# A change to a kernel

A Trainium2 kernel in raw Bass. Each change is traced through the code before it is run; then its result is given, and at the end why.

## The inputs

From the reference program:

~~~python
kernel_name = 'mk_conv_seq_d1_conv_nchw1024_r2_447b41'
_drawn_inputs = setup_inputs
def setup_inputs(seed: int=0):
    np.random.seed(seed)
    _w = jnp.asarray
    def _rec_inputs():
        import jax
        import jax.numpy as jnp
        _gk = jax.random.key(seed)
        x = -4.65e-05 + 0.9999 * jax.random.normal(jax.random.fold_in(_gk, 1), (8, 512, 32, 48), jnp.float32)
        return x
    x = _rec_inputs()
    def _L0_conv_setup():
        import jax, jax.numpy as jnp
        import numpy as np
        EPS = 1e-12
        key = jax.random.key(seed)
        k1, k2, k3, k4 = jax.random.split(key, 4)
        B, C, H, W_sp = (8, 512, 32, 48)
        N = 40
        x = jax.random.normal(k1, (B, C, H, W_sp), dtype=jnp.float32)
        centroids = jax.random.normal(k2, (N, C), dtype=jnp.float32)
        W = jax.random.normal(k3, (C, C), dtype=jnp.float32) * 0.02
        b = jax.random.normal(k4, (C,), dtype=jnp.float32) * 0.02
        return {'x': x, 'centroids': centroids, 'W': W, 'b': b}
    _L0_conv_all = _L0_conv_setup()
    _L0_conv_in = {k: v for k, v in _L0_conv_all.items() if k in ('centroids', 'W', 'b')}
    del _L0_conv_all
    return {'x': x, 'L0_conv_centroids': _L0_conv_in['centroids'], 'L0_conv_W': _L0_conv_in['W'], 'L0_conv_b': _L0_conv_in['b']}
def setup_inputs(seed=0):
    import zlib
    import numpy as np
    out = dict(_drawn_inputs(seed))
    spreads = {}
    factors = {}
    for name, (base, spread) in spreads.items():
        noise = np.random.default_rng([zlib.crc32(name.encode()), seed]).standard_normal(out[name].shape)
        drawn = base * np.exp(spread * noise) if base else spread * noise
        out[name] = jnp.asarray(drawn.astype(out[name].dtype))
    for name, factor in factors.items():
        out[name] = (out[name] * factor).astype(out[name].dtype)
    return out
~~~

## The kernel

This version passes the check below. Parts that the changes do not touch are left out, as marked.

~~~python
from contextlib import ExitStack
import numpy as np
import concourse.bass as bass
from concourse import mybir
F32 = mybir.dt.float32
F32R = mybir.dt.float32r
BF16 = mybir.dt.bfloat16
ALU = mybir.AluOpType
ACT = mybir.ActivationFunctionType
AXIS_X = mybir.AxisListType.X
P = 128
BATCH, C, HW, N = 8, 512, 32 * 48, 40
KC = C // P
UNIT = 512
PARTS = HW // UNIT
UNITS = BATCH * PARTS
TILES = UNIT // P
Q = 4
QT = UNIT // Q
BLK = 32
NPAD = 64
HALF = TILES // 2
COPIES = 3
USED = COPIES * N
NK = P
LAG = 2
LOW = P // 2
EPS = 1e-12
TAIL = UNITS - 1 - PARTS
SPLIT = 2
DIRECT = 2
TURNED = (PARTS + 1, PARTS + 2)
def wait(eng, sem, value):
    if value > 0:
        eng.wait_ge(sem, value)
def y_on_vector(g, h):
    return g == 0 or (g >= TAIL and h == 1)
def low_on_vector(g, h):
    return g >= TAIL and h == 1
def made(on_vector, g, h):
    by_vector = sum(on_vector(*divmod(i, 2)) for i in range(2 * g + h + 1))
    return by_vector, 2 * g + h + 1 - by_vector
def split(g):
    return g > 2 * PARTS and g % PARTS < SPLIT
def splits(g):
    return sum(split(i) for i in range(g + 1))
def sum_order(b):
    return (2, 0, 1) if b >= 2 else (0, 1, 2)
def by_vector(g):
    return sum(i not in TURNED for i in range(PARTS, g + 1))
def blocks_loaded(g):
    return sum(i not in TURNED and (g - i) % 2 == 0 for i in range(PARTS, g + 1))
def folded(g):
    return max(0, g + 1 - DIRECT)
def build(nc, x, cent, w, bias, out):
    ctx = ExitStack()
    with ctx:
        def sb(name, shape, dt):
            return ctx.enter_context(nc.sbuf_tensor(name, shape, dt))
        def ps(name, shape):
            return ctx.enter_context(nc.psum_tensor(name, shape, F32))
        def sem(name):
            return ctx.enter_context(nc.semaphore(name))
        X = [sb(f"x{j}", [P, KC, HW], F32) for j in range(2)]
        XS = [sb(f"xs{j}", [P, C // BLK, QT], F32) for j in range(2)]
        XT = sb("xt", [P, PARTS, TILES, C], F32)
        XR = sb("xr", [P, SPLIT, TILES, C], F32)
        Z = [sb(f"z{j}", [P, KC, UNIT], F32) for j in range(2)]
        SQ = sb("sq", [P, 2, UNIT], F32)
        upper_sum = sb("upper_sum", [LOW, UNIT], F32)
        SHL = sb("shl", [P, UNIT], F32R)
        YH = [sb(f"yh{j}", [P, KC, UNIT], F32R) for j in range(2)]
        YL = [sb(f"yl{j}", [P, KC, UNIT], F32R) for j in range(2)]
        WH = sb("wh", [P, KC, C], F32R)
        WL = sb("wl", [P, KC, C], F32R)
        OUT = [sb(f"o{j}", [P, KC, UNIT], F32) for j in range(2)]
# ... lines 77 to 83 left out
        G = sb("g", [NK, C], BF16)
# ... lines 85 to 109 left out
        def mean(b):
            return al[0:NK, :] if b == 0 else fa[0:NK, 0, :]
        def alpha(g):
            return gat[:, 0, :] if g == 1 else al[:, :]
        first_in = [[sem(f"first_in{u}_{k}") for k in range(KC)] for u in range(PARTS)]
        x_in = [[sem(f"x_in{j}_{u}") for u in range(PARTS)] for j in range(2)]
# ... lines 116 to 122 left out
        wT_ps, wh_done, wl_done = sem("wt_ps"), sem("wh_done"), sem("wl_done")
        xp_done, xe_dve, xe_act = sem("xp_done"), sem("xe_dve"), sem("xe_act")
        sims_done, simS_done, simT_done = sem("sims_done"), sem("sims_kept"), sem("simt_done")
        arg_step, oh_done, oh3_done = sem("arg_step"), sem("oh_done"), sem("oh3_done")
        ohP_done, ohT_in, ohT_done = sem("ohp_done"), sem("oht_in"), sem("oht_done")
        tr_done, c_done, cop_done = sem("tr_done"), sem("c_done"), sem("cop_done")
        sumsH_done, sumsL_done = sem("sumsh_done"), sem("sumsl_done")
        rc_step, mean_step, rest_step, g_ready = sem("rc_step"), sem("mean_step"), sem("rest_step"), sem("g_ready")
        gat_done, z_done, sq_done = sem("gat_done"), sem("z_done"), sem("sq_done")
        pair_done, s_done, sh_done, sl_done = sem("pair_done"), sem("s_done"), sem("sh_done"), sem("sl_done")
        rest1_done, rest2_done = sem("rest1_done"), sem("rest2_done")
# ... lines 134 to 143 left out
        def wT(k):
            return (gat[:, 0, :], gat[:, 1, :], main[:, 0, :], main[:, 1, :])[k]
        def span(g):
            return slice(g % PARTS * UNIT, (g % PARTS + 1) * UNIT)
        def pair(h):
            return slice(2 * h, 2 * h + 2)
        def banks(g, h):
            return main if g < DIRECT and h == 1 else gat
        def squares(g, h):
            if g < DIRECT:
                return OUT[g][:, pair(h), :]
            return SQ[:, :, :] if h == 0 else gat[:, :, :]
        def halfword(words, which):
            return words.rearrange("p t c -> p (t c)").bitcast(BF16).rearrange("p (c w) -> p c w", w=2)[:, :, which]
        def plain(g):
            return g < PARTS or g in TURNED
        def wait_onehot(eng, b):
            if b == 0:
                eng.wait_ge(ohT_done, 1)
            else:
                eng.wait_ge(ohT_in, 16 * b)
        def wait_y(eng, g, h):
            by_vector, by_pool = made(y_on_vector, g, h)
            if y_on_vector(g, h):
                eng.wait_ge(y_dve, by_vector)
            else:
                eng.wait_ge(y_pool, by_pool)
        def wait_low(eng, g, h):
            by_vector, by_pool = made(low_on_vector, g, h)
            if low_on_vector(g, h):
                eng.wait_ge(lo_dve, by_vector)
            else:
                eng.wait_ge(lo_pool, by_pool)
        @block.sync
        def _(sp):
            def load_x(g):
                b, u = divmod(g, PARTS)
                if b >= 2:
                    for h in range(2):
                        wait_y(sp, g - 2 * PARTS, h)
                sp.dma_start(X[b % 2][:, :, span(g)], x_rows[b, :, :, span(g)]).then_inc(x_in[b % 2][u], 16)
            def load_xs(g):
                wait(sp, tr_done, by_vector(g - 2))
                for q in range(Q):
                    at = g % PARTS * UNIT + q * QT
                    sp.dma_start(XS[g % 2][q * BLK:(q + 1) * BLK, :, :], x_blocks[g // PARTS, :, :, at:at + QT]
                                 ).then_inc(xs_in[g % 2], 16)
            def transpose_onehot(b):
                sp.wait_ge(oh3_done, b + 1)
                wait(sp, gat_done, 2 * PARTS * (b - 1))
                sp.dma_start_transpose(ohT[b % 2][:, :].rearrange("n (s i) -> n s i", i=P),
                                       oh3[:, :, :].rearrange("p s n -> p (s n)")).then_inc(ohT_in, 16)
            def store(g):
                sp.wait_ge(relu_done, KC * (g + 1))
                sp.dma_start(out_rows[g // PARTS, :, :, span(g)], OUT[g % 2][:, :, :]).then_inc(out_done[g % 2], 16)
            sp.dma_start(craw[column_tiles[0], :], cent).then_inc(c_in[0], 16)
            for u in range(PARTS):
                for k in range(KC):
                    sp.dma_start(X[0][:, k, span(u)], x_rows[0, :, k, span(u)]).then_inc(first_in[u][k], 16)
                    if (u, k) == (0, 1):
                        sp.dma_start(craw[column_tiles[1], :], cent).then_inc(c_in[1], 16)
            sp.dma_start(Wraw[:, :, :], w.rearrange("(k p) c -> p k c", p=P)).then_inc(w_in, 16)
            with nc.allow_non_contiguous_dma(reason="512 bias values, once"):
                sp.dma_start(bcol[:, :], bias.rearrange("(k p) -> p k", p=P)).then_inc(b_in, 16)
            load_x(3)
            load_xs(3)
            load_x(4)
            load_x(5)
            load_xs(6)
            load_xs(7)
            transpose_onehot(1)
            load_x(6)
            load_xs(8)
            load_x(7)
            for g in range(PARTS, UNITS):
                store(g - 3)
                if g + 5 < UNITS:
                    load_x(g + 5)
                if g % PARTS == 1 and g // PARTS + 1 < BATCH:
                    transpose_onehot(g // PARTS + 1)
                if g + 6 < UNITS:
                    load_xs(g + 6)
            store(UNITS - 3)
            store(UNITS - 2)
            g = UNITS - 1
            for o in range(KC):
                sp.wait_ge(relu_done, KC * g + o + 1)
                sp.dma_start(out[BATCH - 1, o * P:(o + 1) * P, span(g)], OUT[g % 2][:, o, :]
                             ).then_inc(out_done[g % 2], 16)
            sp.wait_ge(out_done[1 - g % 2], 16 * (UNITS // 2))
            sp.wait_ge(out_done[g % 2], 16 * (UNITS // 2 - 1 + KC))
        @block.gpsimd
        def _(pool):
# ... lines 237 to 255 left out
            pool.tensor_copy(select[:, :], select0).then_inc(const_done, 1)
            def y_half(g, h):
                if y_on_vector(g, h):
                    return
                pool.wait_ge(za_done, 2 * g + h + 1)
                z = Z[g % 2][:, pair(h), :]
                pool.tensor_tensor(z, z, X[g // PARTS % 2][:, pair(h), span(g)], ALU.add).then_inc(y_pool, 1)
            def low_half(g, h):
                if low_on_vector(g, h):
                    return
                pool.wait_ge(hi_done, 2 * g + h + 1)
                wait(pool, main_done, KC * (g - 1))
                pool.tensor_tensor(YL[g % 2][:, pair(h), :], Z[g % 2][:, pair(h), :],
                                   YH[g % 2][:, pair(h), :].bitcast(F32), ALU.subtract).then_inc(lo_pool, 1)
            def first_rest(g):
                pool.wait_ge(tr_done, by_vector(g))
                xt = XT[:, g % PARTS, :, :]
                pool.tensor_tensor(XR[:, g % PARTS, :, :].rearrange("p t c -> p (t c)"),
                                   xt.rearrange("p t c -> p (t c)"), halfword(xt, 1), ALU.subtract
                                   ).then_inc(rest1_done, 1)
            def add_chunks(g):
                sq = OUT[g]
                pool.wait_ge(sq_done, 2 * g + 2)
                pool.tensor_tensor(sq[:, 0:2, :], sq[:, 0:2, :], sq[:, 2:4, :], ALU.add).then_inc(two_done, 1)
                pool.wait_ge(two_done, g + 1)
                pool.tensor_tensor(sq[:, 0, :], sq[:, 0, :], sq[:, 1, :], ALU.add).then_inc(four_done, 1)
            for g in range(DIRECT):
                add_chunks(g)
            for g in range(UNITS):
                y_half(g, 0)
                y_half(g, 1)
                low_half(g, 0)
                low_half(g, 1)
                if g + 5 < UNITS and split(g + 5):
                    first_rest(g + 5)
        @block.vector
        def _(dve):
            v_ = nc.vector
            def keep_transposed():
                dve.wait_ge(xp_done, 1)
                v_.tensor_copy(XT[:, 0, 0:HALF, :], gat[:, :, :]).then_inc(xe_dve, 1)
            def transpose_half(g, h):
                M = C // BLK
                blocks = slice(h * M // 2, (h + 1) * M // 2)
                if h == 0:
                    dve.wait_ge(xs_in[g % 2], 16 * Q * blocks_loaded(g))
                    dve.wait_ge(c_done, g - PARTS + 1 if g < 3 * PARTS else g // PARTS * PARTS)
                last = v_.transpose(XT[:, g % PARTS, :, :].rearrange("p t (m j) -> p m t j", j=BLK)[:, blocks, :, :],
                                    XS[g % 2][:, blocks, :])
                if h == 1:
                    last.then_inc(tr_done, 1)
            def second_rest(g):
                dve.wait_ge(rest1_done, splits(g))
                xr = XR[:, g % PARTS, :, :]
                v_.tensor_tensor(halfword(xr, 0), xr.rearrange("p t c -> p (t c)"), halfword(xr, 1), ALU.subtract
                                 ).then_inc(rest2_done, 1)
            def best_sims(b):
                dve.wait_ge(simT_done, b + 1)
                wait(dve, oh_done, b)
                v_.tensor_reduce(best[:, :], simT, AXIS_X, ALU.max).then_inc(arg_step, 1)
            def first_best(b):
                shape = [P, PARTS * TILES, N]
                dve.wait_ge(arg_step, 4 * b + 1)
                v_.tensor_tensor(simT, simT, best[:, :].unsqueeze(2).to_broadcast(shape), ALU.is_ge
                                 ).then_inc(arg_step, 1)
                dve.wait_ge(arg_step, 4 * b + 2)
                v_.tensor_tensor(rank[:, :, :], simT, weight[:, :].unsqueeze(1).to_broadcast(shape), ALU.mult
                                 ).then_inc(arg_step, 1)
                dve.wait_ge(arg_step, 4 * b + 3)
                v_.tensor_reduce(first, rank[:, :, :], AXIS_X, ALU.max).then_inc(arg_step, 1)
                dve.wait_ge(arg_step, 4 * b + 4)
                wait(dve, c_done, PARTS * b)
                wait(dve, oh3_done, b)
                v_.tensor_tensor(oh[:, :, 0:N], rank[:, :, :], first.unsqueeze(2).to_broadcast(shape), ALU.is_equal
                                 ).then_inc(oh_done, 1)
            def counts(b):
                dve.wait_ge(ohT_done, b + 1)
                wait(dve, g_ready, b)
                v_.tensor_scalar(count1[:, :], count[:, :], 1.0, None, ALU.max).then_inc(rc_step, 1)
                dve.wait_ge(rc_step, 2 * b + 1)
                v_.reciprocal(rcount[:, :], count1[:, :]).then_inc(rc_step, 1)
            def low_clusters(b):
                dve.wait_ge(sumsH_done, b + 1)
                wait(dve, cop_done, b)
                v_.tensor_tensor(sumsL[:, :], sumP[:, :], sumsH[:, :].bitcast(F32), ALU.subtract
                                 ).then_inc(sumsL_done, 1)
            def rest_of_mean(b):
                dve.wait_ge(mean_step, 2 * b + 2)
                v_.scalar_tensor_tensor(out=mean(b), in0=part[:, :], scalar=below2[:, :], in1=mean(b),
                                        op0=ALU.mult, op1=ALU.add).then_inc(rest_step, 1)
                dve.wait_ge(rest_step, 2 * b + 1)
                v_.tensor_copy(part[:, :], mean(b)).then_inc(rest_step, 1)
            def parts_of_mean(b):
                dve.wait_ge(rest_step, 2 * b + 2)
                wait(dve, gat_done, 2 * PARTS * b)
                v_.scalar_tensor_tensor(out=G[:, :], in0=part[:, :], scalar=below3[:, :], in1=mean(b),
                                        op0=ALU.mult, op1=ALU.add).then_inc(g_ready, 1)
            def delta(g, h):
                dve.wait_ge(gat_done, 2 * g + h + 1)
                if g >= 2:
                    wait_low(dve, g - 2, h)
                v_.tensor_tensor(Z[g % 2][:, pair(h), :], banks(g, h)[:, :, :],
                                 X[g // PARTS % 2][:, pair(h), span(g)], ALU.subtract).then_inc(z_done, 1)
            def add_squares(g):
                upper = squares(g, 1)
                dve.wait_ge(sq_done, 2 * g + 2)
                v_.tensor_tensor(SQ[:, 0, :], SQ[:, 0, :], upper[:, 0, :], ALU.add).then_inc(pair_done, 1)
                v_.tensor_tensor(upper[:, 1, :], SQ[:, 1, :], upper[:, 1, :], ALU.add).then_inc(pair_done, 1)
                dve.wait_ge(pair_done, 2 * folded(g))
                wait(dve, za_done, 2 * g)
                v_.tensor_tensor(al[:, :], SQ[:, 0, :], upper[:, 1, :], ALU.add).then_inc(s_done, 1)
            def fold(g):
                dve.wait_ge(upper_done, folded(g))
                v_.tensor_tensor(al[0:LOW, :], upper_sum[:, :], al[0:LOW, :], ALU.add).then_inc(fold_done, 1)
            def low_sum(g):
                dve.wait_ge(sh_done, folded(g))
                v_.tensor_tensor(SHL[LOW:P, :], al[0:LOW, :], SHL[0:LOW, :].bitcast(F32), ALU.subtract
                                 ).then_inc(sl_done, 1)
            def scale(g, h):
                dve.wait_ge(exp_done, g + 1)
                z = Z[g % 2][:, pair(h), :]
                v_.tensor_tensor(z, z, alpha(g).unsqueeze(1).to_broadcast([P, 2, UNIT]), ALU.mult
                                 ).then_inc(za_done, 1)
            def y_half(g, h):
                if not y_on_vector(g, h):
                    return
                dve.wait_ge(za_done, 2 * g + h + 1)
                z = Z[g % 2][:, pair(h), :]
                v_.tensor_tensor(z, z, X[g // PARTS % 2][:, pair(h), span(g)], ALU.add).then_inc(y_dve, 1)
            def low_half(g, h):
                if not low_on_vector(g, h):
                    return
                dve.wait_ge(hi_done, 2 * g + h + 1)
                wait(dve, main_done, KC * (g - 1))
                v_.tensor_tensor(YL[g % 2][:, pair(h), :], Z[g % 2][:, pair(h), :],
                                 YH[g % 2][:, pair(h), :].bitcast(F32), ALU.subtract).then_inc(lo_dve, 1)
            def low_weights(k):
                dve.wait_ge(wh_done, k + 1)
                v_.tensor_tensor(WL[:, k, :], wT(k), WH[:, k, :].bitcast(F32), ALU.subtract).then_inc(wl_done, 1)
# ... lines 395 to 397 left out
            v_.memset(oh3[:, :, USED:NK], 0.0).then_inc(const_done, 1)
            for n in range(N):
                last = v_.memset(weight[:, n:n + 1], float(NPAD - n))
            last.then_inc(const_done, 1)
            dve.wait_ge(norm_step, 4)
            s = lambda c: cstat[:, c:c + 1]
            v_.tensor_scalar(s(2), s(1), EPS, None, ALU.max).then_inc(norm_step, 1)
            dve.wait_ge(norm_step, 5)
            v_.reciprocal(s(3), s(2)).then_inc(norm_step, 1)
            dve.wait_ge(norm_step, 6)
            v_.scalar_tensor_tensor(out=s(4), in0=s(0), scalar=s(3), in1=s(2),
                                    op0=ALU.mult, op1=ALU.add).then_inc(norm_step, 1)
            dve.wait_ge(norm_step, 7)
            v_.tensor_scalar(s(5), s(4), 0.5, EPS, ALU.mult, ALU.max).then_inc(norm_step, 1)
            dve.wait_ge(norm_step, 8)
            v_.reciprocal(s(6), s(5)).then_inc(norm_step, 1)
            dve.wait_ge(const_done, 7)
            keep_transposed()
            best_sims(0)
            first_best(0)
            low_weights(0)
            low_weights(1)
            low_clusters(0)
            transpose_half(3, 0)
            counts(0)
            low_weights(2)
            rest_of_mean(0)
            parts_of_mean(0)
            low_weights(3)
            for g in range(DIRECT):
                delta(g, 0)
                delta(g, 1)
                if g == 0:
                    transpose_half(3, 1)
            best_sims(1)
            first_best(1)
            scale(0, 0)
            y_half(0, 0)
            scale(0, 1)
            y_half(0, 1)
            transpose_half(6, 0)
            transpose_half(6, 1)
            scale(1, 0)
            scale(1, 1)
            transpose_half(7, 0)
            transpose_half(7, 1)
            counts(1)
            low_clusters(1)
            delta(2, 0)
            delta(2, 1)
            add_squares(2)
            rest_of_mean(1)
            parts_of_mean(1)
            fold(2)
            low_sum(2)
            for g in range(PARTS, UNITS):
                b, p = divmod(g, PARTS)
                beside = b + 1 < BATCH
                delta(g, 0)
                scale(g - 1, 0)
                scale(g - 1, 1)
                delta(g, 1)
                y_half(g - 1, 1)
                if beside and p < 2 and g > PARTS:
                    transpose_half(g + 4, 0)
                if beside and p == 2:
                    low_clusters(b + 1)
                    counts(b + 1)
                add_squares(g)
                if beside and p == 0 and g > PARTS:
                    transpose_half(g + 4, 1)
                fold(g)
                if beside and p == 2:
                    rest_of_mean(b + 1)
                if beside and p == 1:
                    best_sims(b + 1)
                low_sum(g)
                low_half(g - 1, 1)
                if beside and p == 1:
                    first_best(b + 1)
                    transpose_half(g + 4, 1)
                if beside and p == 2:
                    parts_of_mean(b + 1)
                    if g + 4 < UNITS:
                        transpose_half(g + 4, 0)
                        transpose_half(g + 4, 1)
                if g + 3 < UNITS and split(g + 3):
                    second_rest(g + 3)
            g = UNITS - 1
            scale(g, 0)
            scale(g, 1)
            y_half(g, 1)
            low_half(g, 1)
        @block.scalar
        def _(act):
            a_ = nc.scalar
            def keep_transposed(u, half):
                act.wait_ge(xp_done, 2 * u + half + 1)
                a_.activation(XT[:, u, HALF * half:HALF * (half + 1), :], (gat, main)[half][:, :, :],
                              ACT.Copy).then_inc(xe_act, 1)
            def keep_turned(g, half):
                done = PARTS * 2 + 2 * TURNED.index(g) + half + 1
                act.wait_ge(xp_done, done)
                a_.activation(XT[:, g % PARTS, HALF * half:HALF * (half + 1), :], (gat, main)[half][:, :, :],
                              ACT.Copy).then_inc(xe_act, 1)
            def square(g, h):
                act.wait_ge(z_done, 2 * g + h + 1)
                if g < DIRECT:
                    act.wait_ge(wT_ps, KC)
                    act.wait_ge(const_done, 7)
                elif h == 0:
                    wait(act, s_done, folded(g - 1))
                a_.activation(squares(g, h), Z[g % 2][:, pair(h), :], ACT.Square).then_inc(sq_done, 1)
            def move_upper(g):
                act.wait_ge(s_done, folded(g))
                a_.activation(upper_sum[:, :], al[LOW:P, :], ACT.Copy).then_inc(upper_done, 1)
            def high_sum(g):
                act.wait_ge(fold_done, folded(g))
                wait(act, one_done, g)
                a_.activation(SHL[0:LOW, :], al[0:LOW, :], ACT.Copy).then_inc(sh_done, 1)
            def exp(g):
                act.wait_ge(one_done, g + 1)
                a_.activation(alpha(g), alpha(g), ACT.Exp, scale=-1.0 / C).then_inc(exp_done, 1)
            def high_half(g, h):
                wait_y(act, g, h)
                wait(act, main_done, KC * (g - 1))
                a_.activation(YH[g % 2][:, pair(h), :], Z[g % 2][:, pair(h), :], ACT.Copy).then_inc(hi_done, 1)
            def relu(g, o):
                if g < 0:
                    return
                act.wait_ge(main_done, KC * g + o + 1)
                if o == 0:
                    wait(act, out_done[g % 2], 16 * (g // 2))
                a_.activation(OUT[g % 2][:, o, :], main[:, o % 2, :], ACT.Relu, bias=bcol[:, o:o + 1]
                              ).then_inc(relu_done, 1)
            def copy_sims(g):
                b, u = divmod(g, PARTS)
                act.wait_ge(sims_done, g + 1)
                wait(act, simT_done, b)
                dst, src = simS[:, u, :, :].rearrange("p t s -> p (t s)"), simP[u]
                if not plain(g):
                    dst = simS[:, u, :, :].rearrange("p t (q i) -> p q t i", q=Q)
                    src = simP[u].rearrange("p (q t i) -> p q t i", q=Q, t=HALF)
                a_.activation(dst, src, ACT.Copy, scale=cstat[:, 6:7]).then_inc(simS_done, 1)
            def copy_onehot(b):
                act.wait_ge(oh_done, b + 1)
                if b > 0:
                    if b == 1:
                        act.wait_ge(ohP_done, 1)
                    else:
                        act.wait_ge(ohT_in, 16 * (b - 1))
                a_.activation(oh3[:, :, 0:USED].rearrange("p s (r n) -> p s r n", r=COPIES), oh[:, :, 0:N].unsqueeze(2).to_broadcast(
                    [P, PARTS * TILES, COPIES, N]), ACT.Copy).then_inc(oh3_done, 1)
            def evacuate_onehot():
                act.wait_ge(ohP_done, 1)
                a_.activation(ohT[0][:, :], ohP[0:NK, 0:HW], ACT.Copy, accum_out=count[:, :]
                              ).then_inc(ohT_done, 1)
            def count_onehot(b):
                wait_onehot(act, b)
                act.wait_ge(simT_done, b + 1)
                wait(act, g_ready, b)
                a_.activation(simS[:, :, :, :].rearrange("p u t s -> p (u t s)").bitcast(BF16)[0:NK, 0:HW],
                              ohT[b % 2][:, :], ACT.Copy, accum_out=count[:, :]).then_inc(ohT_done, 1)
            def copy_sums(b):
                act.wait_ge(c_done, PARTS * (b + 1))
                wait(act, cop_done, b)
                a_.activation(sumsH[:, :], sumP[:, :], ACT.Copy).then_inc(sumsH_done, 1)
            def scale_means(b):
                act.wait_ge(rc_step, 2 * b + 2)
                act.wait_ge(cop_done, b + 1)
                a_.activation(mean(b), mean(b), ACT.Copy, scale=rcount[:, :]).then_inc(mean_step, 1)
            def high_means(b):
                act.wait_ge(mean_step, 2 * b + 1)
                wait(act, g_ready, b)
                a_.activation(part[:, :], mean(b), ACT.Copy).then_inc(mean_step, 1)
# ... lines 573 to 587 left out
            def high_weights(k):
                act.wait_ge(wT_ps, k + 1)
                a_.activation(WH[:, k, :], wT(k), ACT.Copy).then_inc(wh_done, 1)
            copy_sims(0)
            copy_sims(1)
            keep_transposed(0, 1)
            copy_sims(2)
            keep_transposed(1, 0)
            keep_transposed(1, 1)
            keep_transposed(2, 0)
            keep_transposed(2, 1)
            high_weights(0)
            high_weights(1)
            copy_onehot(0)
            copy_sums(0)
            evacuate_onehot()
            high_weights(2)
            scale_means(0)
            high_means(0)
            high_weights(3)
            act.wait_ge(b_in, 16)
            copy_sims(3)
            copy_sims(4)
            square(0, 0)
            copy_sims(5)
            square(0, 1)
            square(1, 0)
            keep_turned(4, 0)
            keep_turned(4, 1)
            square(1, 1)
            exp(0)
            keep_turned(5, 0)
            keep_turned(5, 1)
            copy_onehot(1)
            high_half(0, 0)
            high_half(0, 1)
            exp(1)
            count_onehot(1)
            high_half(1, 0)
            copy_sums(1)
            relu(0, 0)
            relu(0, 1)
            square(2, 0)
            square(2, 1)
            scale_means(1)
            high_means(1)
            move_upper(2)
            high_half(1, 1)
            relu(0, 2)
            relu(0, 3)
            high_sum(2)
            for g in range(PARTS, UNITS):
                b, p = divmod(g, PARTS)
                beside = b + 1 < BATCH
                if g > PARTS:
                    relu(g - 3, 3)
                    exp(g - 1)
                square(g, 0)
                if beside and p == 2:
                    copy_sums(b + 1)
                    count_onehot(b + 1)
                    high_half(g - 1, 0)
                    square(g, 1)
                    relu(g - 2, 0)
                    high_half(g - 1, 1)
                    scale_means(b + 1)
                    move_upper(g)
                    high_means(b + 1)
                    relu(g - 2, 1)
                    high_sum(g)
                else:
                    relu(g - 2, 0)
                    if g == PARTS:
                        exp(g - 1)
                    square(g, 1)
                    if beside:
                        copy_sims(3 * b + 3 + 2 * p)
                    high_half(g - 1, 0)
                    if beside and p == 0:
                        copy_sims(3 * b + 4)
                    if not beside:
                        relu(g - 2, 1)
                    move_upper(g)
                    if not beside:
                        high_sum(g)
                    if g == PARTS:
                        relu(g - 2, 1)
                    high_half(g - 1, 1)
                    if beside and p == 0 and g > PARTS:
                        relu(g - 2, 1)
                    if beside:
                        high_sum(g)
                    if beside and p == 1:
                        relu(g - 2, 1)
                relu(g - 2, 2)
                if beside and p == 1:
                    copy_onehot(b + 1)
            g = UNITS - 1
            relu(g - 2, 3)
            exp(g)
            relu(g - 1, 0)
            high_half(g, 0)
            relu(g - 1, 1)
            high_half(g, 1)
            relu(g - 1, 2)
            relu(g - 1, 3)
# ... lines 694 to 696 left out
        def _(pe):
            t_ = nc.tensor
            def similarities(g):
                b, u = divmod(g, PARTS)
                if b > 0:
                    pe.wait_ge(x_in[b % 2][u], 16 * ((b + 1) // 2))
                if b == 1:
                    pe.wait_ge(ohT_done, 1)
                wait(pe, g_ready, b if b > 1 else 0)
                if u == 2:
                    pe.wait_ge(simS_done, PARTS * b + 1)
                rows = X[b % 2]
                for k in range(KC):
                    if b == 0:
                        pe.wait_ge(first_in[u][k], 16)
                    for h in range(2):
                        toks = rows[:, k, span(g)]
                        if plain(g):
                            toks = toks.rearrange("p (t h i) -> p t h i", t=HALF, h=2)[:, :, h, :]
                        else:
                            toks = toks.rearrange("p (q t h i) -> p q t h i", q=Q, t=HALF, h=2)[:, :, :, h, :]
                        last = t_.matmul(simP[u][NPAD * h:NPAD * (h + 1), :], cT[:, k, :], toks,
                                         start=(k == 0), stop=(k == KC - 1))
                last.then_inc(sims_done, 1)
            def transpose_sims(b):
                pe.wait_ge(simS_done, PARTS * (b + 1))
                for u in range(PARTS):
                    for t in range(HALF):
                        s = u * HALF + t
                        last = t_.transpose(fa[:, s // 4, (s % 4) * P:(s % 4 + 1) * P], simS[:, u, t, :], ident[:, :])
                last.then_inc(simT_done, 1)
            def slot(u, t):
                return u * TILES + t
            def transpose_onehot():
                pe.wait_ge(oh3_done, 1)
                for s in range(PARTS * TILES):
                    last = t_.transpose(ohP[0:NK, s * P:(s + 1) * P], oh3[:, s, :], identb[:, :])
                last.then_inc(ohP_done, 1)
            def sum_clusters(b, u):
                opens, closes = u == sum_order(b)[0], u == sum_order(b)[-1]
                if opens:
                    pe.wait_ge(oh_done, b + 1)
                    wait(pe, sumsL_done, b)
                if PARTS * b + u in TURNED:
                    pe.wait_ge(xe_act, 5 + 2 * (TURNED.index(PARTS * b + u) + 1))
                elif b > 0:
                    pe.wait_ge(tr_done, by_vector(PARTS * b + u))
                else:
                    pe.wait_ge(xe_dve, 1)
                    pe.wait_ge(xe_act, 2 * u + 1)
                x_parts, onehot = (XT[:, u, :, :].rearrange("p t c -> p (t c)"),), oh[:, :, :]
                if split(PARTS * b + u):
                    pe.wait_ge(oh3_done, b + 1)
                    pe.wait_ge(rest2_done, splits(PARTS * b + u))
                    x_parts = (halfword(XT[:, u, :, :], 1), halfword(XR[:, u, :, :], 1), halfword(XR[:, u, :, :], 0))
                    onehot = oh3[:, :, 0:NPAD]
                for t in range(HALF):
                    for i, x_part in enumerate(x_parts):
                        for h in range(2):
                            tile = HALF * h + t
                            last = t_.matmul(sumP[NPAD * h:NPAD * (h + 1), :], onehot[:, slot(u, tile), :],
                                             x_part[:, tile * C:(tile + 1) * C],
                                             start=(opens and t == 0 and i == 0),
                                             stop=(closes and t == HALF - 1 and i == len(x_parts) - 1))
                last.then_inc(c_done, 1)
            def add_halves(b):
                pe.wait_ge(sumsH_done, b + 1)
                pe.wait_ge(sumsL_done, b + 1)
                rows = select[:, :]
                t_.matmul(mean(b), rows, sumsH[:, :], start=True, stop=False)
                t_.matmul(mean(b), rows, sumsL[:, :], start=False, stop=True).then_inc(cop_done, 1)
            def gather(g, h):
                b = g // PARTS
                pe.wait_ge(g_ready, b + 1)
                wait_onehot(pe, b)
                if g == 0:
                    pe.wait_ge(wl_done, KC // 2 * (h + 1))
                elif g < DIRECT:
                    pe.wait_ge(z_done, 2 * (g - 1) + h + 1)
                elif h == 1:
                    pe.wait_ge(z_done, 2 * g + 1)
                elif g == DIRECT:
                    pe.wait_ge(za_done, 2 * g)
                else:
                    pe.wait_ge(s_done, folded(g - 1))
                toks = ohT[b % 2][:, span(g)]
                if not plain(g):
                    toks = toks.rearrange("n (t q i) -> n q t i", t=TILES, q=Q)
                for j in range(2):
                    k = 2 * h + j
                    last = t_.matmul(banks(g, h)[:, j, :], G[:, k * P:(k + 1) * P], toks, start=True, stop=True)
                last.then_inc(gat_done, 1)
            def sum_squares(g):
                pe.wait_ge(sh_done, folded(g))
                pe.wait_ge(sl_done, folded(g))
                t_.matmul(al[:, :], ones[:, :], SHL[:, :], start=True, stop=True).then_inc(one_done, 1)
            def sum_squares_direct(g):
                pe.wait_ge(four_done, g + 1)
                t_.matmul(alpha(g), ones[:, :].bitcast(F32), OUT[g][:, 0, :], start=True, stop=True
                          ).then_inc(one_done, 1)
            def convolve(g, o, ks=range(KC)):
                if ks[0] == 0:
                    wait(pe, relu_done, KC * g + o - 1)
                rows = slice(o * P, (o + 1) * P)
                for k in ks:
                    if o == 0 and k % 2 == 0:
                        pe.wait_ge(hi_done, 2 * g + k // 2 + 1)
                        wait_low(pe, g, k // 2)
                    t_.matmul(main[:, o % 2, :], WH[:, k, rows], YH[g % 2][:, k, :], start=(k == 0), stop=False)
                    t_.matmul(main[:, o % 2, :], WH[:, k, rows], YL[g % 2][:, k, :], start=False, stop=False)
                    last = t_.matmul(main[:, o % 2, :], WL[:, k, rows], YH[g % 2][:, k, :], start=False,
                                     stop=(k == KC - 1))
                if ks[-1] == KC - 1:
                    last.then_inc(main_done, 1)
            def transpose_x(u, half):
                if (u, half) == (1, 0):
                    pe.wait_ge(xe_dve, 1)
                elif u > 0:
                    pe.wait_ge(xe_act, 2 * (u - 1) + half)
                for t in range(HALF):
                    at = u * UNIT + (HALF * half + t) * P
                    for k in range(KC):
                        last = t_.transpose((gat, main)[half][:, t, k * P:(k + 1) * P], X[0][:, k, at:at + P],
                                            ident[:, :])
                last.then_inc(xp_done, 1)
            def turn(g, half):
                if g == TURNED[0]:
                    pe.wait_ge(z_done, 3 + half)
                else:
                    pe.wait_ge(xe_act, 6 + half)
                for t in range(HALF):
                    at = g % PARTS * UNIT + (HALF * half + t) * P
                    for k in range(KC):
                        last = t_.transpose((gat, main)[half][:, t, k * P:(k + 1) * P], X[1][:, k, at:at + P],
                                            ident[:, :])
                last.then_inc(xp_done, 1)
            def keep_busy(times):
                for _ in range(times):
                    t_.matmul(al[:, 0:P], ones[:, :].bitcast(F32), ones[:, :].bitcast(F32), start=True, stop=True)
            pe.wait_ge(ones_done, 1)
            keep_busy(5)
            pe.wait_ge(ident_done, 5)
            pe.wait_ge(c_in[0], 16)
            for k in range(KC):
                last = t_.transpose(sumP[:, k * N:(k + 1) * N], craw[0:N, k * P:(k + 1) * P], ident[0:N, 0:N])
            last.then_inc(cT_ps, 1)
            keep_busy(2)
            pe.wait_ge(cT_done, 2)
            def transpose_weights(k):
                pe.wait_ge(w_in, 16)
                pe.wait_ge(xe_act, 4 if k < 2 else 5)
                for o in range(KC):
                    last = t_.transpose(wT(k)[:, o * P:(o + 1) * P], Wraw[:, o, k * P:(k + 1) * P], ident[:, :])
                last.then_inc(wT_ps, 1)
            def high_passes(ks):
                for o in range(2):
                    for k in ks:
                        for weights in (WH, WL):
                            t_.matmul(main[:, o, :], weights[:, k, o * P:(o + 1) * P], YH[0][:, k, :],
                                      start=(k == 0 and weights is WH), stop=False)
            similarities(0)
            transpose_x(0, 0)
            similarities(1)
            transpose_x(0, 1)
            similarities(2)
            transpose_x(1, 0)
            transpose_sims(0)
            transpose_x(1, 1)
            transpose_x(2, 0)
            transpose_x(2, 1)
            transpose_weights(0)
            transpose_weights(1)
            pe.wait_ge(const_done, 7)
            sum_clusters(0, 0)
            sum_clusters(0, 1)
            sum_clusters(0, 2)
            transpose_onehot()
            transpose_weights(2)
            add_halves(0)
            transpose_weights(3)
            similarities(3)
            similarities(4)
            gather(0, 0)
            gather(0, 1)
            similarities(5)
            gather(1, 0)
            gather(1, 1)
            transpose_sims(1)
            turn(4, 0)
            turn(4, 1)
            turn(5, 0)
            sum_squares_direct(0)
            turn(5, 1)
            sum_clusters(1, 0)
            sum_clusters(1, 1)
            pe.wait_ge(xe_act, 5 + 2 * len(TURNED))
            pe.wait_ge(hi_done, 1)
            high_passes(range(0, 2))
            sum_squares_direct(1)
            pe.wait_ge(hi_done, 2)
            high_passes(range(2, KC))
            sum_clusters(1, 2)
            wait_low(pe, 0, 0)
            wait_low(pe, 0, 1)
            for o in range(2):
                for k in range(KC):
                    last = t_.matmul(main[:, o, :], WH[:, k, o * P:(o + 1) * P], YL[0][:, k, :],
                                     start=False, stop=(k == KC - 1))
                last.then_inc(main_done, 1)
            gather(2, 0)
            gather(2, 1)
            convolve(0, 2, range(0, 2))
            add_halves(1)
            convolve(0, 2, range(2, KC))
            convolve(0, 3)
            for g in range(PARTS, UNITS):
                b, p = divmod(g, PARTS)
                beside = b + 1 < BATCH
                gather(g, 0)
                if beside and p == 2:
                    for u in sum_order(b + 1):
                        sum_clusters(b + 1, u)
                    gather(g, 1)
                    convolve(g - LAG, 0)
                    add_halves(b + 1)
                else:
                    convolve(g - LAG, 0)
                    if g == PARTS:
                        sum_squares(g - 1)
                    gather(g, 1)
                    if beside and p == 0:
                        similarities(3 * b + 3)
                        similarities(3 * b + 4)
                    if beside and p == 1:
                        similarities(3 * b + 5)
                convolve(g - LAG, 1)
                if beside and p == 1:
                    transpose_sims(b + 1)
                convolve(g - LAG, 2)
                convolve(g - LAG, 3)
                sum_squares(g)
            for g in range(UNITS - LAG, UNITS):
                for o in range(KC):
                    convolve(g, o)
def kernel(x, L0_conv_centroids, L0_conv_W, L0_conv_b):
    import concourse.bacc as bacc
# ... lines 943 to 952 left out
    args = [nc.dram_tensor(n, a.shape, F32, kind="ExternalInput").ap() for n, a in arrays.items()]
    out = nc.dram_tensor("out", (BATCH, C, HW), F32, kind="ExternalOutput").ap()
    build(nc, *args, out)
    got = run_bass_kernel_spmd(nc, [arrays], core_ids=[0])
    return got.results[0]["out"].reshape(shape)
~~~

## The check

Each version is built for the chip and then run in the instruction-level simulator with its race detector on. The run must end, and the outputs must be finite and agree with the reference within bounds. A version can fail by a data race, a semaphore race, a deadlock, NaN or inf, wrong values, a read of memory that it has not written, or a refusal by the build. The simulator fills memory that was never written with NaN and refuses most reads of bytes that still belong to an earlier tile.

## Change 1, to the kernel above

~~~diff
--- before.py
+++ after.py
@@ -34,7 +34,7 @@
     if value > 0:
         eng.wait_ge(sem, value)
 def y_on_vector(g, h):
-    return g == 0 or (g >= TAIL and h == 1)
+    return g == 0 or (g == 1 or g >= TAIL) and h == 1
 def low_on_vector(g, h):
     return g >= TAIL and h == 1
 def made(on_vector, g, h):
@@ -45,7 +45,7 @@
 def splits(g):
     return sum(split(i) for i in range(g + 1))
 def sum_order(b):
-    return (2, 0, 1) if b >= 2 else (0, 1, 2)
+    return (0, 1, 2) if b == 0 else (1, 2, 0) if b == 1 else (2, 0, 1)
 def by_vector(g):
     return sum(i not in TURNED for i in range(PARTS, g + 1))
 def blocks_loaded(g):
@@ -206,9 +206,9 @@
             with nc.allow_non_contiguous_dma(reason="512 bias values, once"):
                 sp.dma_start(bcol[:, :], bias.rearrange("(k p) -> p k", p=P)).then_inc(b_in, 16)
             load_x(3)
-            load_xs(3)
             load_x(4)
             load_x(5)
+            load_xs(3)
             load_xs(6)
             load_xs(7)
             transpose_onehot(1)
@@ -299,7 +299,7 @@
                 blocks = slice(h * M // 2, (h + 1) * M // 2)
                 if h == 0:
                     dve.wait_ge(xs_in[g % 2], 16 * Q * blocks_loaded(g))
-                    dve.wait_ge(c_done, g - PARTS + 1 if g < 3 * PARTS else g // PARTS * PARTS)
+                    dve.wait_ge(c_done, g // PARTS * PARTS)
                 last = v_.transpose(XT[:, g % PARTS, :, :].rearrange("p t (m j) -> p m t j", j=BLK)[:, blocks, :, :],
                                     XS[g % 2][:, blocks, :])
                 if h == 1:
@@ -418,31 +418,30 @@
             low_weights(0)
             low_weights(1)
             low_clusters(0)
-            transpose_half(3, 0)
             counts(0)
             low_weights(2)
             rest_of_mean(0)
             parts_of_mean(0)
             low_weights(3)
-            for g in range(DIRECT):
-                delta(g, 0)
-                delta(g, 1)
-                if g == 0:
-                    transpose_half(3, 1)
+            delta(0, 0)
+            delta(0, 1)
+            transpose_half(3, 0)
             best_sims(1)
             first_best(1)
+            delta(1, 0)
+            delta(1, 1)
             scale(0, 0)
             y_half(0, 0)
+            transpose_half(3, 1)
             scale(0, 1)
             y_half(0, 1)
+            scale(1, 0)
+            scale(1, 1)
+            low_clusters(1)
+            counts(1)
+            y_half(1, 1)
             transpose_half(6, 0)
             transpose_half(6, 1)
-            scale(1, 0)
-            scale(1, 1)
-            transpose_half(7, 0)
-            transpose_half(7, 1)
-            counts(1)
-            low_clusters(1)
             delta(2, 0)
             delta(2, 1)
             add_squares(2)
@@ -611,20 +610,20 @@
             square(0, 0)
             copy_sims(5)
             square(0, 1)
-            square(1, 0)
             keep_turned(4, 0)
             keep_turned(4, 1)
-            square(1, 1)
-            exp(0)
             keep_turned(5, 0)
             keep_turned(5, 1)
+            exp(0)
+            square(1, 0)
+            square(1, 1)
             copy_onehot(1)
             high_half(0, 0)
             high_half(0, 1)
             exp(1)
+            copy_sums(1)
             count_onehot(1)
             high_half(1, 0)
-            copy_sums(1)
             relu(0, 0)
             relu(0, 1)
             square(2, 0)
@@ -772,7 +771,7 @@
                 if g == 0:
                     pe.wait_ge(wl_done, KC // 2 * (h + 1))
                 elif g < DIRECT:
-                    pe.wait_ge(z_done, 2 * (g - 1) + h + 1)
+                    pe.wait_ge(xe_act, 5 + 2 * len(TURNED) - 1 + h)
                 elif h == 1:
                     pe.wait_ge(z_done, 2 * g + 1)
                 elif g == DIRECT:
@@ -821,7 +820,7 @@
                 last.then_inc(xp_done, 1)
             def turn(g, half):
                 if g == TURNED[0]:
-                    pe.wait_ge(z_done, 3 + half)
+                    pe.wait_ge(z_done, 1 + half)
                 else:
                     pe.wait_ge(xe_act, 6 + half)
                 for t in range(HALF):
@@ -879,23 +878,23 @@
             gather(0, 0)
             gather(0, 1)
             similarities(5)
-            gather(1, 0)
-            gather(1, 1)
+            turn(4, 0)
             transpose_sims(1)
-            turn(4, 0)
             turn(4, 1)
             turn(5, 0)
+            turn(5, 1)
+            gather(1, 0)
             sum_squares_direct(0)
-            turn(5, 1)
-            sum_clusters(1, 0)
+            gather(1, 1)
             sum_clusters(1, 1)
-            pe.wait_ge(xe_act, 5 + 2 * len(TURNED))
+            sum_clusters(1, 2)
+            pe.wait_ge(z_done, 4)
             pe.wait_ge(hi_done, 1)
             high_passes(range(0, 2))
+            sum_clusters(1, 0)
             sum_squares_direct(1)
             pe.wait_ge(hi_done, 2)
             high_passes(range(2, KC))
-            sum_clusters(1, 2)
             wait_low(pe, 0, 0)
             wait_low(pe, 0, 1)
             for o in range(2):
~~~

### Trace

1. The hunks, in order.
 - `y_on_vector`: (1,1) moves from Pool to Vector; touches Z[1], y_dve, y_pool.
 - `sum_order`: b=1 becomes (1,2,0); touches the open and close of the sumP group.
 - sync queue: `load_xs(3)` goes after `load_x(5)`; touches XS[1], xs_in[1].
 - `transpose_half`: the c_done wait becomes `g // PARTS * PARTS`; touches XT.
 - Vector prelude: 3's halves, delta(1), scale(1), low_clusters/counts(1) move; `y_half(1, 1)` added; `transpose_half(7, 0)` and `transpose_half(7, 1)` removed.
 - Scalar prelude: keep_turned before exp(0) and square(1); copy_sums(1) before count_onehot(1).
 - `gather` for g=1: waits xe_act 8+h.
 - `turn(4)`: waits z_done 1+half.
 - Tensor prelude: turns before gather(1); sum_clusters(1) in order 1, 2, 0; `z_done, 4` replaces the xe_act wait.

2. y_on_vector. Does every waiter count the same? `made` now gives (1,0) → y_pool 1 and (1,1) → y_dve 3. Vector issues y_half (0,0), (0,1), (1,1), so y_dve is 1, 2, 3. Pool's `y_half(1, 1)` returns at once. The main loop calls `y_half(g - 1, 1)` from g-1=2, so nothing is done twice. The `made` helper closes it.

3. sum_order(1). PE issues (1,1), (1,2), (1,0); `opens` is true at u=1, where `pe.wait_ge(oh_done, b + 1)` and sumsL_done 1 stand; `closes` is true at u=0. For b=0 the order is still 0, 1, 2. One group in sumP stays open across all three, and the high_passes between them write main. No second start falls in sumP.

4. load_xs(3) and c_done. load_xs(3) waits by_vector(1)=0. Load 6 waits by_vector(4)=1, load 7 by_vector(5)=1, load 8 by_vector(6)=2. The new c_done wait for 3 is 3 (was 1), for 6 it is 6 (was 4), for 8 it is 6 (was 6, since 8-3+1=6). All are stronger or equal, and c_done 6 needs sum_clusters(1,0), which needs only tr_done 1. Stage 6 writes XT[:,0] after that reader finished. No cycle from this hunk.

5. gat and main in the PE prelude. gather(0,0) fills gat, gather(0,1) fills main (`banks`). turn(4,0) waits z_done 1, so delta(0,0) has read gat; turn(4,1) waits z_done 2, so delta(0,1) has read main. ACT's xe_act is 5 after keep_transposed, then 6, 7, 8, 9 for keep_turned (4,0), (4,1), (5,0), (5,1). turn(5,0) waits 6, turn(5,1) waits 7, gather(1,0) waits 8, gather(1,1) waits 9. high_passes into main waits z_done 4, which is delta(1,1). sum_squares_direct(1) into gat[:,0] waits four_done 2, hence sq_done 4, hence z_done 4. Every handover of a bank is held by a completion semaphore.

6. Does the prelude get through? ACT: keep_turned, then exp(0) on one_done 1; PE gives that after gather(1,0), which needs xe_act 8, already earlier on ACT. square(1) needs z_done 4; Vector's delta(1) follows first_best(1), which needs simT_done 2, from copy_sims(3..5). high_half(0,0) needs y_dve 1, which scale(0,0) and y_half(0,0) give. sum_clusters(1,0) needs tr_done 1 from transpose_half(3,1), before scale(0,1). copy_sums(1) needs c_done 6; low_clusters(1) needs sumsH_done 2; counts(1) needs ohT_done 2, with sync's transpose_onehot(1) behind tr_done 1 and oh3_done 2. All these run in order. Declarations and the aliases of simP, fa and ohP are partly left out.

7. The removed block: who transposes tile 7 now? In the main loop, `if beside and p < 2 and g > PARTS: transpose_half(g + 4, 0)` is false at g=3, and so is the p == 0 line for half 1. g=4 does 8, g=5 does 9, g=6 does 10. So no call with 7 remains. Yet `by_vector(7)` counts 3, 6, 7 = 3 and `by_vector(8)` = 4. Actual tr_done: 3 → 1, 6 → 2, 8 → 3.

8. Who waits on tr_done 3? split(7): 7 > 6 and 7 % 3 = 1 < 2, so true. Pool, at the end of its iteration g=2, runs first_rest(7): `pool.wait_ge(tr_done, by_vector(g))`, value 3. The sync queue at g=3, after store(0) and load_x(8), stands in load_xs(9), `wait(sp, tr_done, by_vector(g - 2))`, also 3. The only thing that can bring 3 is transpose_half(8,1) on Vector at g=4.

9. Can Vector reach it? Vector at g=3 needs low_half(1), squares, folds: Pool has done low_half(2) before blocking, and ACT needs y(2) and main_done 4 for high_half(2). So g=3 completes. At g=4 (p=1): delta(4,0) needs lo for (2,0), done; scale(3) needs exp(3), which needs sum_squares(3), done; transpose_half(8,0) runs, but only `if h == 1: last.then_inc(tr_done, 1)`, so tr_done stays 2. Then add_squares(4), then fold(4): `dve.wait_ge(upper_done, folded(g))`, value 3.

10. upper_done 3 comes from ACT's move_upper(4). At g=4 ACT takes the else branch: relu(2,0), square(4,1), copy_sims(8), `high_half(g - 1, 0)` = high_half(3,0), and only then move_upper(4). high_half(3,0) runs `wait_y(act, 3, 0)`, not on Vector (TAIL = 24-1-3 = 20), so it waits on y_pool: indices 0 to 6, less the three on Vector, gives 4. Pool's y_half(2,0) and (2,1) bring y_pool to 3 with (1,0). The fourth is y_half(3,0), behind first_rest(7).

11. The cycle: Pool first_rest(7) waits tr_done 3 ← Vector transpose_half(8,1), queued after fold(4) ← upper_done 3 ← ACT move_upper(4), queued after high_half(3,0) ← y_pool 4 ← Pool y_half(3,0), queued after first_rest(7). The Trainium skill states that the ScalarE, VectorE and GpSimdE queues are strict FIFO, so none of these can pass another. The passing code avoided it because 7's transposes brought tr_done to 3 in the prelude.

12. Could wrong values show first? Had tr_done 3 come from tile 8, first_rest(7) would read XT[:,1] still holding tile 4. That point is not reached, since the cycle closes before.

13. Weighing: the new bank orders and waits hold, and no unordered access was found in the prelude. The dropped transposes of tile 7 leave tr_done one short on every schedule, and the wait cycle at g=4 is certain. The forecast is that the run stops in a deadlock.

Verdict before the run: it deadlocks (chance of passing: 3 in 100).

### Result

The version deadlocked.

~~~text
DeadlockException: Deadlock detected!
simulate(): machine quiescent with 33 timeline(s) still parked — deadlock:
  core 0 I-104: parked on SemWait { wait: SyncWait { sync_type: semaphore, id: 148, ant_name: Some("tr_done"), wait_mode: sem_ge_imm, wait_value: Some(3), wait_reg: None }, receive_overhead_ns: 0 }
  core 0 I-1599: parked on SemWait { wait: SyncWait { sync_type: semaphore, id: 173, ant_name: Some("y_pool"), wait_mode: sem_ge_imm, wait_value: Some(4), wait_reg: None }, receive_overhead_ns: 4 }
  core 0 I-2817: parked on SemWait { wait: SyncWait { sync_type: semaphore, id: 179, ant_name: Some("relu_done"), wait_mode: sem_ge_imm, wait_value: Some(10), wait_reg: None }, receive_overhead_ns: 29 }
  core 0 I-351: parked on SemWait { wait: SyncWait { sync_type: semaphore, id: 148, ant_name: Some("tr_done"), wait_mode: sem_ge_imm, wait_value: Some(3), wait_reg: None }, receive_overhead_ns: 35 }
~~~

## Trying a fix

Steps 7 to 11 found it: tr_done stuck below 3 parks two waiters, and y_pool below 4 closes the cycle. Both `g > PARTS` guards exclude tile 7 at g=3; dropping them supplies it before fold(3), keeping the prelude's removal. The message prints four of 33 timelines.

~~~diff
--- before.py
+++ after.py
@@ -458,5 +458,5 @@
                 delta(g, 1)
                 y_half(g - 1, 1)
-                if beside and p < 2 and g > PARTS:
+                if beside and p < 2:
                     transpose_half(g + 4, 0)
                 if beside and p == 2:
@@ -464,5 +464,5 @@
                     counts(b + 1)
                 add_squares(g)
-                if beside and p == 0 and g > PARTS:
+                if beside and p == 0:
                     transpose_half(g + 4, 1)
                 fold(g)
~~~

At g=3 both halves of tile 7 run, so tr_done counts 3, 6, 7, 8 as `by_vector` does. Their waits, c_done 6 and the second load of XS[1], are met by earlier work, and nothing ahead of them needs Pool past low_half(2). The remaining risk is a prelude hazard hidden by the deadlock, perhaps through an alias in the left-out declarations; it seems small. Chance of passing: 88 in 100.

The patched version passed the check.

The run confirms that both halves of tile 7, issued at g=3, let the program finish and pass; the patched version was not run on a chip. It also clears the forecast's doubt about left-out aliases, as far as the check can see. The patch cures the fault and gives up no part of the change. By the code, restoring the two prelude calls would also supply the increment (not run), but would take back their removal.

## Why change 1 failed

The rule is in the code: `by_vector(g)` counts one increment of `tr_done` for every tile from `PARTS` up to g that is not in `TURNED`, so each such tile needs its own `transpose_half(g, 1)`. Before the change, the prelude's calls for tile 7 covered the trip that `g > PARTS` excludes. A chip would hang too (not run), since the Trainium skill states that the Scalar, Vector and Pool queues are strict FIFO, so no engine in the wait cycle can pass its parked wait.

The trace in hindsight. Step 7 decided it, by finding no remaining call for tile 7; steps 8 to 11 follow the wait cycle correctly.

Step 4 is too narrow where it says sum_clusters(1,0) "needs only tr_done 1": that is the only wait in the call itself, but on the Tensor queue the call also stands behind `pe.wait_ge(z_done, 4)`, `pe.wait_ge(hi_done, 1)` and the first `high_passes`. The failing run had got past the prelude: the parked waits for `y_pool` 4 and `relu_done` 10 are those of `high_half(3, 0)` and `convolve(2, 3)`, both in the trip g=4.

In the patched version the stale read that step 12 considers cannot arise, since the third increment of `tr_done` is tile 7's own.

To carry over. When a change removes a producing call from an unrolled prelude, list by hand which loop trip now issues it. Then compare the actual increments with any helper, such as `by_vector`, that computes wait values by counting indices.
